# A change to a kernel

A Trainium2 kernel in raw Bass. Each change is traced through the code before it is run; then its result is given, and at the end why.

## The inputs

From the reference program:

~~~python
kernel_name = 'mk_sandwich_d1_jaxref_r8_a41854'
_drawn_inputs = setup_inputs
def setup_inputs(seed: int=0):
    np.random.seed(seed)
    _w = jnp.asarray
    def _L0_attn_setup():
        import jax, jax.numpy as jnp
        import numpy as np
        from jax import lax
        D_MODEL = 128
        STATE_DIM = 64
        BATCH = 4
        SEQ_LEN = 1024
        def _cayley_eigenvalues(a_params, n):
            half = n // 2
            a_full = jnp.zeros((n,), dtype=a_params.dtype)
            a_full = a_full.at[1:half + 1].set(a_params)
            a_full = a_full.at[half + 1:].set(-a_params[::-1][:n - half - 1])
            a_hat = jnp.fft.fft(a_full)
            omega = jnp.imag(a_hat)
            ones = jnp.ones_like(omega)
            num = lax.complex(ones, -omega)
            den = lax.complex(ones, omega)
            return num / den
        key = jax.random.key(seed)
        k1, k2, k3, k4 = jax.random.split(key, 4)
        u = jax.random.normal(k1, (BATCH, SEQ_LEN, D_MODEL), dtype=jnp.float32)
        a_params = jax.random.normal(k2, (STATE_DIM // 2,), dtype=jnp.float32) * 0.1
        B_w = jax.random.normal(k3, (STATE_DIM, D_MODEL), dtype=jnp.float32) / np.sqrt(D_MODEL)
        C_w = jax.random.normal(k4, (D_MODEL, STATE_DIM), dtype=jnp.float32) / np.sqrt(STATE_DIM)
        D = jnp.ones((D_MODEL,), dtype=jnp.float32)
        return {'u': u, 'a_params': a_params, 'B_w': B_w, 'C_w': C_w, 'D': D}
    _L0_attn_in = _L0_attn_setup()
    def _L0_ffn_setup():
        import jax, jax.numpy as jnp
        import numpy as np
        B, S, H = (2, 128, 128)
        E, F = (8, 512)
        GATE_TEMP = 0.1
        key = jax.random.key(seed)
        ks = jax.random.split(key, 6)
        s_h = 1.0 / np.sqrt(H)
        s_f = 1.0 / np.sqrt(F)
        return {'hidden_states': jax.random.normal(ks[0], (B, S, H), dtype=jnp.float32), 'w_router': jax.random.normal(ks[1], (H, E), dtype=jnp.float32) * s_h, 'w_gating': jax.random.normal(ks[2], (H, E), dtype=jnp.float32) * s_h, 'w_gate': jax.random.normal(ks[3], (E, H, F), dtype=jnp.float32) * s_h, 'w_up': jax.random.normal(ks[4], (E, H, F), dtype=jnp.float32) * s_h, 'w_down': jax.random.normal(ks[5], (E, F, H), dtype=jnp.float32) * s_f}
    _L0_ffn_in = _L0_ffn_setup()
    _d = {'L0_attn_u': _L0_attn_in['u'], 'L0_attn_a_params': _L0_attn_in['a_params'], 'L0_attn_B_w': _L0_attn_in['B_w'], 'L0_attn_C_w': _L0_attn_in['C_w'], 'L0_attn_D': _L0_attn_in['D'], 'L0_ffn_w_router': _L0_ffn_in['w_router'], 'L0_ffn_w_gating': _L0_ffn_in['w_gating'], 'L0_ffn_w_gate': _L0_ffn_in['w_gate'], 'L0_ffn_w_up': _L0_ffn_in['w_up'], 'L0_ffn_w_down': _L0_ffn_in['w_down']}
    _x0 = _d['L0_attn_u']
    _d['L0_attn_u'] = jax.random.normal(jax.random.fold_in(jax.random.key(seed), 1), (16, 512, 128), dtype=_x0.dtype)
    del _x0
    return _d
def setup_inputs(seed=0):
    import zlib
    import numpy as np
    out = dict(_drawn_inputs(seed))
    spreads = {'L0_attn_D': (1.0, 0.2)}
    factors = {}
    for name, (base, spread) in spreads.items():
        noise = np.random.default_rng([zlib.crc32(name.encode()), seed]).standard_normal(out[name].shape)
        drawn = base * np.exp(spread * noise) if base else spread * noise
        out[name] = jnp.asarray(drawn.astype(out[name].dtype))
    for name, factor in factors.items():
        out[name] = (out[name] * factor).astype(out[name].dtype)
    return out
~~~

## The kernel

This version passes the check below. Parts that the changes do not touch are left out, as marked.

~~~python
from contextlib import ExitStack
import numpy as np
import concourse.bass as bass
from concourse import mybir
P = 128
NCHUNK, SEQ, D = 16, 512, 128
NT = SEQ // P
NS = 64
E, F = 8, 512
NB = F // P
UNITS = E * NB
WCOLS = 3 * F
LAG = 3
RING = 4
GATE_SHARP = 10.0
AHEAD = 4
PIECES = WCOLS // F
TENSOR_AT = {"turn_cw": 4, "turn_x": 5, "bu": 9, "c": 15, "turn_y": 16, "turn_xe": 26,
             "logits": 27}
SCALAR_AT = {"cw_t": 3, "hi_x": 8, "du": 8, "hi_w": 13, "fin_a": 19, "fin_b": 20, "z_a": 18, "z_b": 18,
             "norm_a": 24, "norm_b": 25, "hi_xe": 26, "silus": 28}
VECTOR_AT = {"weights": 1, "stats_x": 1, "var_x": 2, "norm_x": 3, "lo_x": 7, "enter": 8, "scan": 9,
# ... lines 23 to 25 left out
GPSIMD_AT = {"rstd_x": 2, "fin_rstd": 15, "fin_add": 21, "rstd_y": 16, "residual": 18, "rstd_x1": 22}
LN_EPS = 1e-5
MIX_EPS = 1e-9
HALF = SEQ // 2
WARM = (13, 3, 6, 18, 3)
SPLIT_BEFORE = (8, 10)
SMALL = 32
PROJ = P + D + 2 * E
FIN_STORED = 16 * (D // SMALL)
X1S = 3
POOL_LO = (1, 3)
def on_pool(k):
    return k % 4 in POOL_LO
N_POOL_LO = sum(on_pool(k) for k in range(UNITS))
N_DVE_LO = UNITS - N_POOL_LO
def lo_count(k):
    return sum(on_pool(j) == on_pool(k) for j in range(k + 1))
def build(nc, x_in, proj_in, a_in, sines_in, d_in, wgate_in, wup_in, wdown_in, out):
    f32, f32r = mybir.dt.float32, mybir.dt.float32r
    ALU, ACT, AX = mybir.AluOpType, mybir.ActivationFunctionType, mybir.AxisListType
    x_tok = x_in.rearrange("b (j p) d -> b p j d", p=P)
    out_tok = out.rearrange("b (j p) d -> b p j d", p=P)
    wdown_v = wdown_in.rearrange("e (b p) h -> e p b h", p=P)
    out_dram = nc.dram_tensor("out_scratch", [SEQ, D], f32, kind="Internal").ap()
    cw_dram = nc.dram_tensor("cw_scratch", [2, E * NT, P], f32, kind="Internal").ap()
    with ExitStack() as ctx:
        def sb(name, shape, dt=f32):
            return ctx.enter_context(nc.sbuf_tensor(name, shape, dt))
        def ps(name):
            return ctx.enter_context(nc.psum_tensor(name, [P, SEQ], f32))
        def sem(name):
            return ctx.enter_context(nc.semaphore(name))
        ident = sb("ident", [P, P])
# ... lines 59 to 68 left out
        cw_b = sb("cw_b", [P, 4, SEQ])
        y_part = sb("y_part", [P, 2, SEQ])
        acc = sb("acc", [P, 2, SEQ])
# ... lines 72 to 76 left out
        x1 = sb("x1", [P, X1S, NT, D])
        o_sb = sb("o_sb", [P, NT, D])
# ... lines 79 to 94 left out
        stats2, mv2 = sb("stats2", [P, NT, 6]), sb("mv2", [P, NT, 2])
        var_eps2, rstd2, shift2 = sb("var_eps2", [P, NT]), sb("rstd2", [P, NT]), sb("shift2", [P, NT])
        g_ps, u_ps = [ps("g0"), ps("g1")], [ps("u0"), ps("u1")]
        y_ps = [ps("y0"), ps("y1")]
        m_ps = ps("m_ps")
        n_ps = ps("n_ps")
        angle_loaded, x_loaded, small_loaded, out_free = sem("angle_loaded"), sem("x_loaded"), sem("small_loaded"), sem("out_free")
        w_loaded = [sem("w_loaded0"), sem("w_loaded1")]
        w_hi_done, w_lo_done = sem("w_hi_done"), sem("w_lo_done")
        const_ready = sem("const_ready")
        proj_split, omega_ready, trig_link, trig_ready = sem("proj_split"), sem("omega_ready"), sem("trig_link"), sem("trig_ready")
        cw_stored, cw_spread = sem("cw_stored"), [sem(f"cw_spread{i}") for i in range(4)]
        mix_link = sem("mix_link")
        soft_link = sem("soft_link")
        var_ready, rstd_ready = sem("var_ready"), sem("rstd_ready")
        xn_ready, xn_turned = sem("xn_ready"), sem("xn_turned")
        act_hi_ready, act_lo_ready, du_ready = sem("act_hi_ready"), sem("act_lo_ready"), sem("du_ready")
        bu_ready, w_ready, mixed_ready, y_ready = sem("bu_ready"), sem("w_ready"), sem("mixed_ready"), sem("y_ready")
        y_turned, shift_ready, z_ready, x1_ready = sem("y_turned"), sem("shift_ready"), sem("z_ready"), sem("x1_ready")
        x1_shift_ready = sem("x1_shift_ready")
        xe_turned, xe_hi_ready, xe_lo_ready = sem("xe_turned"), sem("xe_hi_ready"), sem("xe_lo_ready")
        logits_ready, raw_read, lg_ready, silus_ready = sem("logits_ready"), sem("raw_read"), sem("lg_ready"), sem("silus_ready")
        cw_ready, cw_turned, cw_t_ready = sem("cw_ready"), sem("cw_turned"), sem("cw_t_ready")
        xn_tile, z_tile, x1_tile, fin_tile = sem("xn_tile"), sem("z_tile"), sem("x1_tile"), sem("fin_tile")
        w_half, act_hi_half, warmed = sem("w_half"), sem("act_hi_half"), sem("warmed")
        g_done, u_done, gate_ready, hid_ready = sem("g_done"), sem("u_done"), sem("gate_ready"), sem("hid_ready")
        hi_ready, lo_dve, lo_pool = sem("hi_ready"), sem("lo_dve"), sem("lo_pool")
        down_done, part_ready, part_added = sem("down_done"), sem("part_ready"), sem("part_added")
        fin_link, fin_turned, fin_var, fin_rstd = sem("fin_link"), sem("fin_turned"), sem("fin_var"), sem("fin_rstd")
        fin_stored, fin_loaded = sem("fin_stored"), sem("fin_loaded")
        fin_shift, fin_z, fin_ready = sem("fin_shift"), sem("fin_z"), sem("fin_ready")
        MIX_LINKS, SOFT_LINKS, FIN_LINKS, ADDS = 11, 8, 3, E - 1
        def for_chunks(body):
            for c in range(NCHUNK):
                body(c, c % 2, c == 0, c == NCHUNK - 1)
        block = ctx.enter_context(nc.Block())
        @block.sync
        def _(sp):
            def load_x(c):
                sp.dma_start(x_sb[:], x_tok[c]).then_inc(x_loaded, 16)
            def load_expert(e):
                if e >= 2:
                    sp.wait_ge(w_lo_done, PIECES * (e - 1))
                s = e % 2
                sp.dma_start(stage[:, s, 0:F], wgate_in[e]).then_inc(w_loaded[s], 16)
                sp.dma_start(stage[:, s, F:2 * F], wup_in[e]).then_inc(w_loaded[s], 16)
                sp.dma_start(stage[:, s, 2 * F:].rearrange("p (b h) -> p b h", b=NB),
                             wdown_v[e]).then_inc(w_loaded[s], 16)
            def store_cw(c, par):
                sp.wait_ge(cw_t_ready, c + 1)
                sp.dma_start(cw_dram[par], cw_t[:]).then_inc(cw_stored, 16)
            def spread_cw(c, par, e, first):
                if e == 0:
                    sp.wait_ge(cw_stored, 16 * (c + 1))
                if not (first and e < 4):
                    sp.wait_ge(part_ready, E * c + e - 3)
                row = cw_dram[par, e * NT:(e + 1) * NT, :].rearrange("j p -> (j p)")
                row = row.rearrange("(a t) -> a t", a=1).broadcast_to([P, SEQ])
                sp.dma_start(cw_b[:, e % 4, :], row).then_inc(cw_spread[e % 4], 16)
            def turn_blocks(c):
                sp.wait_ge(fin_turned, c + 1)
                if c > 0:
                    sp.wait_ge(fin_loaded, 16 * c)
                blocks = out_dram.rearrange("(b c) (a r) -> a c b r", c=SMALL, r=SMALL)
                for a in range(D // SMALL):
                    sp.dma_start(blocks[a], acc_t[a * SMALL:(a + 1) * SMALL, :].rearrange("c (b r) -> c b r", r=SMALL)
                                 ).then_inc(fin_stored, 16)
            def load_blocks(c):
                sp.wait_ge(fin_stored, FIN_STORED * (c + 1))
                if c > 0:
                    sp.wait_ge(fin_z, c)
                sp.dma_start(ffn[:], out_dram.rearrange("(j p) d -> p j d", p=P)).then_inc(fin_loaded, 16)
            def store_out(c):
                sp.wait_ge(fin_ready, c + 1)
                sp.dma_start(out_tok[c], o_sb[:]).then_inc(out_free, 16)
            sp.dma_start(a_col[:], a_in).then_inc(angle_loaded, 16)
            sp.dma_start(sines[:], sines_in).then_inc(angle_loaded, 16)
            load_x(0)
            sp.dma_start(proj[:], proj_in).then_inc(small_loaded, 16)
            sp.dma_start(d_col[:], d_in).then_inc(small_loaded, 16)
            for e in range(AHEAD + 2):
                load_expert(e)
            def body(c, par, first, last):
                if not last:
                    sp.wait_ge(x1_ready, c + 1)
                    load_x(c + 1)
                store_cw(c, par)
                for e in range(E):
                    spread_cw(c, par, e, first)
                    if e == 3 and not first:
                        turn_blocks(c - 1)
                        load_blocks(c - 1)
                    if e == E - 1 and not first:
                        store_out(c - 1)
                    if first and e + AHEAD + 2 < E:
                        load_expert(e + AHEAD + 2)
            for_chunks(body)
            store_out(NCHUNK - 1)
            sp.wait_ge(out_free, 16 * (NCHUNK + 1))
            sp.wait_ge(cw_stored, 16 * NCHUNK)
        @block.tensor
        def _(pe):
            def exact(dst, w_h, w_l, x_h, x_l, start=True, stop=True):
                nc.tensor.matmul(dst, w_h, x_h, start=start, stop=False)
                nc.tensor.matmul(dst, w_h, x_l, start=False, stop=False)
                return nc.tensor.matmul(dst, w_l, x_h, start=False, stop=stop)
            def turn(dst, src):
                for j in range(NT):
                    last = nc.tensor.transpose(dst[:, j * P:(j + 1) * P], src(j), ident[:])
                return last
            def turn_tiles(n):
                for j in range(NT):
                    if j < NT - 1:
                        pe.wait_ge(xn_tile, (NT - 1) * n + j + 1)
                    else:
                        pe.wait_ge(xn_ready, n + 1)
                    last = nc.tensor.transpose(n_ps[:, j * P:(j + 1) * P], xn[:, j, :], ident[:])
                return last
            def keep_warm(n):
                for i in range(n):
                    last = nc.tensor.matmul(y_ps[1][:, 0:2 * P].rearrange("p (a b) -> p a b", a=2), ident[:],
                                            ident[:].unsqueeze(1).broadcast_to([P, 2, P]), start=True, stop=True)
                return last
            def mix_turn_x(c):
                pe.wait_ge(xn_ready, 2 * c + 1)
                pe.wait_ge(cw_t_ready, c)
                turn(n_ps, lambda j: xn[:, j, :]).then_inc(xn_turned, 1)
            def mix_bu(c, prologue=False):
                if prologue:
                    pe.wait_ge(trig_link, 1)
                else:
                    pe.wait_ge(raw_read, c)
                pe.wait_ge(act_hi_ready, 2 * c + 1)
                pe.wait_ge(act_lo_ready, 2 * c + 1)
                exact(m_ps[:], proj_hi[:, 0:P], proj_lo[:, 0:P], act_hi[:], act_lo[:]).then_inc(bu_ready, 1)
            def mix_c(c):
                pe.wait_ge(act_hi_ready, 2 * c + 2)
                pe.wait_ge(act_lo_ready, 2 * c + 2)
                exact(m_ps[:], proj_hi[:, P:P + D], proj_lo[:, P:P + D], act_hi[:], act_lo[:]).then_inc(mixed_ready, 1)
            def mix_turn_y(c, first):
                pe.wait_ge(y_ready, c + 1)
                turn(n_ps, lambda j: y_sb[:, j * P:(j + 1) * P]).then_inc(y_turned, 1)
            def mix_turn_xe(c):
                pe.wait_ge(xn_ready, 2 * c + 2)
                turn(n_ps, lambda j: xn[:, j, :]).then_inc(xe_turned, 1)
            def mix_logits(c, par):
                pe.wait_ge(xe_hi_ready, c + 1)
                pe.wait_ge(xe_lo_ready, c + 1)
                for j in range(NT):
                    t, at = slice(j * P, (j + 1) * P), 4 * E * j
                    nc.tensor.matmul(m_ps[:, at:at + 4 * E], xe_hi[:, par, t], router[:], start=True, stop=False)
                    last = nc.tensor.matmul(m_ps[:, at:at + 2 * E], xe_lo[:, par, t], router[:, 0, :], start=False, stop=True)
                last.then_inc(logits_ready, 1)
            def mix_turn_cw(c):
                pe.wait_ge(cw_ready, c + 1)
                nc.tensor.transpose(n_ps[:, 0:P], cw_pad[:], ident[:]).then_inc(cw_turned, 1)
            def turn_out_last(c, par):
                pe.wait_ge(part_added, ADDS * (c + 1))
                pe.wait_ge(cw_t_ready, c + 1)
                turn(n_ps, lambda j: acc[:, par, j * P:(j + 1) * P]).then_inc(fin_turned, 1)
            def gate_up(c, par, k, first):
                e, b, buf = k // NB, k % NB, k % 2
                if first and b == 0:
                    pe.wait_ge(w_lo_done, PIECES * (e + 1))
                for dst, off, used, done in ((g_ps[buf], 0, gate_ready, g_done), (u_ps[buf], F, hid_ready, u_done)):
                    if not (first and k < 2):
                        pe.wait_ge(used, UNITS * c + k - 1)
                    cols = slice(off + b * P, off + (b + 1) * P)
                    exact(dst[:], w_hi[:, e, cols], w_lo[:, e, cols], xe_hi[:, par, :],
                          xe_lo[:, par, :]).then_inc(done, 1)
            def down(c, k, first, last_unit=False):
                e, b = k // NB, k % NB
                pe.wait_ge(hi_ready, UNITS * c + k + 1)
                if last_unit:
                    pe.wait_ge(lo_dve, N_DVE_LO * NCHUNK + on_pool(k))
                elif on_pool(k):
                    pe.wait_ge(lo_pool, N_POOL_LO * c + lo_count(k))
                else:
                    pe.wait_ge(lo_dve, N_DVE_LO * c + lo_count(k))
                if b == 0 and first and e == 1:
                    pe.wait_ge(warmed, 1)
                if b == 0 and not (first and e < 2):
                    pe.wait_ge(part_ready, E * c + e - 1)
                cols = slice(2 * F + b * D, 2 * F + (b + 1) * D)
                last = exact(y_ps[e % 2][:], w_hi[:, e, cols], w_lo[:, e, cols],
                             hid_hi[:, k % RING, :], hid_lo[:, k % RING, :], start=b == 0, stop=b == NB - 1)
                last.then_inc(down_done, 1)
            pe.wait_ge(angle_loaded, 32)
            nc.tensor.matmul(m_ps[:, 0:1], sines[:], a_col[:], start=True, stop=True).then_inc(omega_ready, 1)
            pe.wait_ge(const_ready, 4)
            keep_warm(WARM[0])
# ... lines 286 to 326 left out
        def _(act):
            def round_piece(e, i):
                if i == 0:
                    act.wait_ge(w_loaded[e % 2], 48 * (e // 2 + 1))
                cols = slice(i * F, (i + 1) * F)
                nc.scalar.activation(w_hi[:, e, cols], stage[:, e % 2, cols], ACT.Copy).then_inc(w_hi_done, 1)
            def mix_hi_x(c):
                act.wait_ge(xn_turned, c + 1)
                nc.scalar.activation(act_hi[:], n_ps[:], ACT.Copy).then_inc(act_hi_ready, 1)
            def mix_du(c):
                nc.scalar.activation(y_sb[:], n_ps[:], ACT.Copy, scale=d_col[:]).then_inc(du_ready, 1)
            def mix_hi_w(c):
                act.wait_ge(w_ready, c + 1)
                nc.scalar.activation(act_hi[:], v_sb[:], ACT.Copy).then_inc(act_hi_ready, 1)
            def mix_z(c, tiles):
                if tiles[0] == 0:
                    act.wait_ge(shift_ready, c + 1)
                for j in tiles:
                    last = nc.scalar.activation(z_sb[:, j, :], n_ps[:, j * P:(j + 1) * P], ACT.Identity,
                                                bias=shift[:, j:j + 1], scale=rstd[:, j:j + 1])
                if tiles[-1] == NT - 1:
                    last.then_inc(z_ready, 1)
            def mix_norm_x1(c, tiles):
                if tiles[0] == 0:
                    act.wait_ge(x1_shift_ready, c)
                for j in tiles:
                    last = nc.scalar.activation(xn[:, j, :], x1[:, c % X1S, j, :], ACT.Identity,
                                                bias=shift[:, j:j + 1], scale=rstd[:, j:j + 1])
                if tiles[-1] == NT - 1:
                    last.then_inc(xn_ready, 1)
            def mix_hi_xe(c, par):
                act.wait_ge(xe_turned, c + 1)
                nc.scalar.activation(xe_hi[:, par, :], n_ps[:], ACT.Copy).then_inc(xe_hi_ready, 1)
            def mix_silus(c):
                act.wait_ge(lg_ready, c + 1)
                nc.scalar.activation(e_neg[:], lg[:], ACT.Silu, bias=-1.0)
                nc.scalar.activation(e_pos[:], lg[:], ACT.Silu, bias=1.0, scale=-1.0).then_inc(silus_ready, 1)
            def mix_cw_t(c, first):
                act.wait_ge(cw_turned, c + 1)
                if not first:
                    act.wait_ge(cw_stored, 16 * c)
                nc.scalar.activation(cw_t[:], n_ps[0:E * NT, 0:P], ACT.Copy).then_inc(cw_t_ready, 1)
            def fin_scale(c, tiles):
                if tiles[0] == 0:
                    act.wait_ge(fin_shift, c + 1)
                    act.wait_ge(out_free, 16 * (c + 1))
                for j in tiles:
                    last = nc.scalar.activation(o_sb[:, j, :], ffn[:, j, :], ACT.Identity,
                                                bias=shift2[:, j:j + 1], scale=rstd2[:, j:j + 1])
                if tiles[-1] == NT - 1:
                    last.then_inc(fin_z, 1)
            def silu(c, k, first):
                act.wait_ge(g_done, UNITS * c + k + 1)
                if not (first and k < 2):
                    act.wait_ge(hid_ready, UNITS * c + k - 1)
                nc.scalar.activation(gate[:, k % 2, :], g_ps[k % 2][:], ACT.Silu).then_inc(gate_ready, 1)
            def hid_high(c, k, first):
                act.wait_ge(hid_ready, UNITS * c + k + 1)
                if not (first and k < RING):
                    act.wait_ge(down_done, UNITS * c + k + 1 - RING)
                nc.scalar.activation(hid_hi[:, k % RING, :], hid[:, k % RING, :], ACT.Copy).then_inc(hi_ready, 1)
            act.wait_ge(const_ready, 4)
# ... lines 389 to 396 left out
            act.wait_ge(w_half, 1)
            nc.scalar.activation(act_hi[:, 0:HALF], v_sb[:, 0:HALF], ACT.Copy).then_inc(act_hi_half, 1)
            act.wait_ge(w_ready, 1)
            nc.scalar.activation(act_hi[:, HALF:], v_sb[:, HALF:], ACT.Copy).then_inc(act_hi_ready, 1)
            for n in range(2 * PIECES, AHEAD * PIECES):
                round_piece(n // PIECES, n % PIECES)
            act.wait_ge(shift_ready, 1)
            for j in range(NT):
                nc.scalar.activation(z_sb[:, j, :], n_ps[:, j * P:(j + 1) * P], ACT.Identity, bias=shift[:, j:j + 1],
                                     scale=rstd[:, j:j + 1]).then_inc(z_tile if j < NT - 1 else z_ready, 1)
            mix_hi_xe(0, 0)
            def body(c, par, first, last):
# ... lines 409 to 427 left out
                        if k == SCALAR_AT["z_a"]:
                            mix_z(c + 1, (0, 1))
                        if k == SCALAR_AT["z_b"]:
                            mix_z(c + 1, (2, 3))
                        if k == SCALAR_AT["norm_a"]:
                            mix_norm_x1(c + 1, (0, 1))
                        if k == SCALAR_AT["norm_b"]:
                            mix_norm_x1(c + 1, (2, 3))
                        if k == SCALAR_AT["hi_xe"]:
                            mix_hi_xe(c + 1, 1 - par)
                        if k == SCALAR_AT["silus"]:
                            mix_silus(c + 1)
                    if not first:
                        if k == SCALAR_AT["fin_a"]:
                            fin_scale(c - 1, (0, 1))
                        if k == SCALAR_AT["fin_b"]:
                            fin_scale(c - 1, (2, 3))
            for_chunks(body)
            hid_high(NCHUNK - 1, UNITS - 1, False)
            act.wait_ge(fin_shift, NCHUNK)
            act.wait_ge(out_free, 16 * NCHUNK)
            for j in range(NT):
                nc.scalar.activation(o_sb[:, j, :], n_ps[:, j * P:(j + 1) * P], ACT.Identity, bias=shift2[:, j:j + 1],
                                     scale=rstd2[:, j:j + 1]).then_inc(fin_tile if j < NT - 1 else fin_z, 1)
        @block.vector
        def _(dve):
            def measure(src, st, link):
                for j in range(NT):
                    last = nc.vector.bn_stats(st[:, j, :], src(j))
                last.then_inc(link, 1)
            def mean_var_1(st, m, ve, link, at):
                dve.wait_ge(link, at + 1)
                nc.vector.tensor_tensor(m[:], st[:, :, 1:3], st[:, :, 4:6], ALU.add)
                nc.vector.tensor_tensor(ve[:], st[:, :, 1], st[:, :, 4], ALU.subtract).then_inc(link, 1)
            def mean_var_2(m, ve, link, at):
                dve.wait_ge(link, at + 2)
                nc.vector.tensor_tensor(m[:], m[:], pair_mean[:], ALU.mult)
                nc.vector.scalar_tensor_tensor(out=ve[:], in0=ve[:], scalar=0.25, in1=ve[:], op0=ALU.mult,
                                               op1=ALU.mult).then_inc(link, 1)
            def mean_var_3(m, ve, link, at):
                dve.wait_ge(link, at + 3)
                return nc.vector.scalar_tensor_tensor(out=ve[:], in0=m[:, :, 1], scalar=LN_EPS, in1=ve[:],
                                                      op0=ALU.add, op1=ALU.add)
            def mean_var(st, m, ve, link, at):
                mean_var_1(st, m, ve, link, at)
                mean_var_2(m, ve, link, at)
                return mean_var_3(m, ve, link, at)
            def normalise(dst, src):
                for j in range(NT):
                    last = nc.vector.tensor_scalar(dst[:, j, :], src(j), mv[:, j, 0:1], rstd[:, j:j + 1],
                                                   ALU.subtract, ALU.mult)
                return last
            def shifts(dst, m, r):
                return nc.vector.scalar_tensor_tensor(out=dst[:], in0=m[:, :, 0], scalar=-1.0, in1=r[:],
                                                      op0=ALU.mult, op1=ALU.mult)
            def mix_stats_x(c):
                dve.wait_ge(x_loaded, 16 * (c + 1))
                measure(lambda j: x_sb[:, j, :], stats, mix_link)
            def mix_var(c, n):
                at = MIX_LINKS * c + (0, 5, 8)[n - 1]
                mean_var(stats, mv, var_eps, mix_link, at).then_inc(var_ready, 1)
            def mix_norm_x(c):
                dve.wait_ge(rstd_ready, 3 * c + 1)
                normalise(xn, lambda j: x_sb[:, j, :]).then_inc(xn_ready, 1)
            def mix_lo_x(c):
                dve.wait_ge(du_ready, c + 1)
                nc.vector.tensor_tensor(act_lo[:], n_ps[:], act_hi[:].bitcast(f32), ALU.subtract).then_inc(act_lo_ready, 1)
            def mix_enter(c):
                dve.wait_ge(bu_ready, c + 1)
                nc.vector.tensor_tensor(v_sb[:], m_ps[:], trig[:], ALU.mult).then_inc(mix_link, 1)
            def mix_scan(c):
                dve.wait_ge(mix_link, MIX_LINKS * c + 4)
                nc.vector.tensor_tensor_scan(sum_sb[:], v_sb[:], v_sb[:], 0.0, ALU.add, ALU.bypass).then_inc(mix_link, 1)
            def mix_leave(c):
                dve.wait_ge(mix_link, MIX_LINKS * c + 5)
                nc.vector.tensor_tensor(v_sb[:], sum_sb[:], trig[:], ALU.mult).then_inc(w_ready, 1)
            def mix_lo_w(c):
                dve.wait_ge(w_ready, c + 1)
                dve.wait_ge(act_hi_ready, 2 * c + 2)
                nc.vector.tensor_tensor(act_lo[:], v_sb[:], act_hi[:].bitcast(f32), ALU.subtract).then_inc(act_lo_ready, 1)
            def mix_y(c):
                dve.wait_ge(mixed_ready, c + 1)
                nc.vector.tensor_tensor(y_sb[:], m_ps[:], y_sb[:], ALU.add).then_inc(y_ready, 1)
            def mix_stats_y(c):
                dve.wait_ge(y_turned, c + 1)
                measure(lambda j: n_ps[:, j * P:(j + 1) * P], stats, mix_link)
            def mix_shift(c):
                dve.wait_ge(rstd_ready, 3 * c + 2)
                shifts(shift, mv, rstd).then_inc(shift_ready, 1)
            def mix_stats_x1(c, par):
                dve.wait_ge(x1_ready, c + 1)
                measure(lambda j: x1[:, c % X1S, j, :], stats, mix_link)
            def mix_shift_x1(c):
                dve.wait_ge(rstd_ready, 3 * c + 3)
                shifts(shift, mv, rstd).then_inc(x1_shift_ready, 1)
            def mix_lo_xe(c, par):
                dve.wait_ge(xe_hi_ready, c + 1)
                nc.vector.tensor_tensor(xe_lo[:, par, :], n_ps[:], xe_hi[:, par, :].bitcast(f32), ALU.subtract).then_inc(xe_lo_ready, 1)
            def groups(t):
                return t[:].rearrange("p j r e -> p (j r) e")
            def wide(t, n):
                return t.unsqueeze(2).broadcast_to([P, t.shape[1], n])
            def mix_softmax_in(c):
# ... lines 531 to 533 left out
                nc.vector.tensor_reduce(out=lg[:].rearrange("p j r e -> p j (r e)"),
                                        in_=m_ps[:, 0:NT * 4 * E].rearrange("p (j h q) -> p j q h", j=NT, h=2),
                                        op=ALU.add, axis=AX.X).then_inc(raw_read, 1)
                dve.wait_ge(raw_read, c + 1)
                nc.vector.tensor_reduce(out=gmax[:].rearrange(pair), in_=groups(lg), op=ALU.max,
                                        axis=AX.X).then_inc(soft_link, 1)
                dve.wait_ge(soft_link, at + 1)
                nc.vector.tensor_tensor(groups(lg), groups(lg), wide(gmax[:].rearrange(pair), E),
                                        ALU.subtract).then_inc(soft_link, 1)
                dve.wait_ge(soft_link, at + 2)
                nc.vector.tensor_tensor(lg[:], lg[:], sharp[:], ALU.mult).then_inc(lg_ready, 1)
            def mix_exps(c):
                at = SOFT_LINKS * c + 2
                dve.wait_ge(silus_ready, c + 1)
                nc.vector.reciprocal(e_pos[:], e_pos[:]).then_inc(soft_link, 1)
                dve.wait_ge(soft_link, at + 1)
                nc.vector.scalar_tensor_tensor(out=groups(lg), in0=groups(e_neg), scalar=-1.0, in1=groups(e_pos),
                                               op0=ALU.mult, op1=ALU.mult).then_inc(soft_link, 1)
            def mix_products(c):
                at = SOFT_LINKS * c + 4
                dve.wait_ge(soft_link, at)
                nc.vector.tensor_tensor(pr[:], lg[:, :, 0, :], lg[:, :, 1, :], ALU.mult)
                nc.vector.tensor_reduce(out=gsum[:].rearrange("p j r -> p (j r)"), in_=groups(lg), op=ALU.add,
                                        axis=AX.X).then_inc(soft_link, 1)
                dve.wait_ge(soft_link, at + 1)
                nc.vector.tensor_reduce(out=psum_[:], in_=pr[:], op=ALU.add, axis=AX.X)
                nc.vector.tensor_tensor(den[:], gsum[:, :, 0], gsum[:, :, 1], ALU.mult).then_inc(soft_link, 1)
            def mix_weights(c):
                at = SOFT_LINKS * c + 6
                dve.wait_ge(soft_link, at)
                nc.vector.scalar_tensor_tensor(out=den[:], in0=den[:], scalar=MIX_EPS, in1=psum_[:],
                                               op0=ALU.mult, op1=ALU.add).then_inc(soft_link, 1)
                dve.wait_ge(soft_link, at + 1)
                nc.vector.reciprocal(den[:], den[:]).then_inc(soft_link, 1)
                dve.wait_ge(soft_link, at + 2)
                nc.vector.tensor_tensor(cw_pad[:, 0:E * NT].rearrange("p (e j) -> p j e", j=NT), pr[:],
                                        wide(den[:], E), ALU.mult).then_inc(cw_ready, 1)
            def fin_turn(c, par):
                dve.wait_ge(part_added, ADDS * (c + 1))
                if c > 0:
                    dve.wait_ge(fin_stored, FIN_STORED * c)
                nc.vector.transpose(acc_t[:], acc[:, par, :]).then_inc(fin_turned, 1)
            def fin_stats(c):
                dve.wait_ge(fin_loaded, 16 * (c + 1))
                measure(lambda j: ffn[:, j, :], stats2, fin_link)
            def fin_stats_last(c):
                dve.wait_ge(fin_turned, c + 1)
                measure(lambda j: n_ps[:, j * P:(j + 1) * P], stats2, fin_link)
            def fin_mean_var(c):
                mean_var(stats2, mv2, var_eps2, fin_link, FIN_LINKS * c).then_inc(fin_var, 1)
            def fin_shifts(c):
                dve.wait_ge(fin_rstd, c + 1)
                shifts(shift2, mv2, rstd2).then_inc(fin_shift, 1)
            def hidden(c, k, first):
                dve.wait_ge(gate_ready, UNITS * c + k + 1)
                dve.wait_ge(u_done, UNITS * c + k + 1)
                if not (first and k < RING):
                    cc, kk = (c, k - RING) if k >= RING else (c - 1, k - RING + UNITS)
                    if on_pool(kk):
                        dve.wait_ge(lo_pool, N_POOL_LO * cc + lo_count(kk))
                    else:
                        dve.wait_ge(lo_dve, N_DVE_LO * cc + lo_count(kk))
                nc.vector.tensor_tensor(hid[:, k % RING, :], gate[:, k % 2, :], u_ps[k % 2][:], ALU.mult).then_inc(hid_ready, 1)
            def hid_low(c, k, first, last_unit=False):
                if on_pool(k) and not last_unit:
                    return
                dve.wait_ge(hi_ready, UNITS * c + k + 1)
                nc.vector.tensor_tensor(hid_lo[:, k % RING, :], hid[:, k % RING, :], hid_hi[:, k % RING, :].bitcast(f32),
                                        ALU.subtract).then_inc(lo_dve, 1)
            def weigh(c, par, e, first):
                dve.wait_ge(down_done, UNITS * c + NB * (e + 1))
                dve.wait_ge(cw_spread[e % 4], 16 * (2 * c + e // 4 + 1))
                if e > 0 and not (first and e < 3):
                    dve.wait_ge(part_added, ADDS * c + max(e - 2, 0))
                dst = acc[:, par, :] if e == 0 else y_part[:, e % 2, :]
                nc.vector.tensor_tensor(dst, y_ps[e % 2][:], cw_b[:, e % 4, :], ALU.mult).then_inc(part_ready, 1)
            links = [0]
            def then(ins, *meanwhile):
                links[0] += 1
                ins.then_inc(trig_link, 1)
                for step in meanwhile:
                    step()
                dve.wait_ge(trig_link, links[0])
            w, w2, r, norm = (ang[:, i:i + 1] for i in range(4))
            nc.vector.memset(half[:], -0.5).then_inc(out_free, 16)
            nc.vector.memset(pair_mean[:, :, 0], 0.5)
            nc.vector.memset(pair_mean[:, :, 1], 1.0 / D)
# ... lines 621 to 637 left out
            def unit(n, *meanwhile):
                co, si = low[:, 0, n:n + 1], low[:, 1, n:n + 1]
                then(nc.vector.tensor_tensor(norm, si, si, ALU.mult), *meanwhile[0:1])
                then(nc.vector.scalar_tensor_tensor(out=norm, in0=co, scalar=co, in1=norm, op0=ALU.mult,
                                                    op1=ALU.add), *meanwhile[1:2])
                then(nc.vector.tensor_scalar(norm, norm, -0.5, 1.5, ALU.mult, ALU.add), *meanwhile[2:3])
                then(nc.vector.tensor_scalar(low[:, :, n:n + 1], low[:, :, n:n + 1], norm, None, ALU.mult))
            unit(1, lambda: mean_var_1(stats, mv, var_eps, mix_link, 0), lambda: mean_var_2(mv, var_eps, mix_link, 0),
                 lambda: mean_var_3(mv, var_eps, mix_link, 0).then_inc(var_ready, 1))
            n = 1
            while n < SMALL:
# ... lines 649 to 665 left out
            while n < SEQ:
                old, new = slice(0, n), slice(n, 2 * n)
                if n == SEQ // 2:
                    then(nc.vector.tensor_scalar(v_cos[:, old], slope[:, old], si, None, ALU.mult))
                    nc.vector.scalar_tensor_tensor(out=trig[:, new], in0=trig[:, old], scalar=co, in1=v_cos[:, old],
                                                   op0=ALU.mult, op1=ALU.add).then_inc(trig_ready, 1)
                    break
                co2, si2 = high[:, 0, level:level + 1], high[:, 1, level:level + 1]
# ... lines 674 to 698 left out
            nc.vector.tensor_tensor(act_lo[:, HALF:], v_sb[:, HALF:], act_hi[:, HALF:].bitcast(f32),
                                    ALU.subtract).then_inc(act_lo_ready, 1)
            mix_y(0)
            mix_stats_y(0)
            mix_var(0, 2)
            mix_shift(0)
            for j in range(NT + 1):
                if j < NT:
# ... lines 707 to 710 left out
                    nc.vector.tensor_tensor(x1[:, 0, j, :], x_sb[:, j, :], z_sb[:, j, :],
                                            ALU.add).then_inc(x1_tile if j < NT - 1 else x1_ready, 1)
                if j > 0:
                    if j < NT:
# ... lines 715 to 721 left out
            for j in range(NT):
                nc.vector.tensor_scalar(xn[:, j, :], x1[:, 0, j, :], mv[:, j, 0:1], rstd[:, j:j + 1], ALU.subtract,
                                        ALU.mult).then_inc(xn_tile if j < NT - 1 else xn_ready, 1)
            mix_lo_xe(0, 0)
            def body(c, par, first, last):
# ... lines 727 to 773 left out
                            mix_shift_x1(c + 1)
                        if k == VECTOR_AT["lo_xe"]:
                            mix_lo_xe(c + 1, 1 - par)
                        if k == VECTOR_AT["softmax"]:
                            mix_softmax_in(c + 1)
                        if k == VECTOR_AT["exps"]:
                            mix_exps(c + 1)
                        if k == VECTOR_AT["products"]:
                            mix_products(c + 1)
                    if not first:
                        if k == VECTOR_AT["fin_turn"]:
                            fin_turn(c - 1, 1 - par)
                        if k == VECTOR_AT["fin_stats"]:
                            fin_stats(c - 1)
                        if k == VECTOR_AT["fin_var"]:
                            fin_mean_var(c - 1)
                        if k == VECTOR_AT["fin_shift"]:
                            fin_shifts(c - 1)
            for_chunks(body)
            hid_low(NCHUNK - 1, UNITS - 1, False, last_unit=True)
            weigh(NCHUNK - 1, (NCHUNK - 1) % 2, E - 2, False)
            weigh(NCHUNK - 1, (NCHUNK - 1) % 2, E - 1, False)
            dve.wait_ge(part_ready, E * NCHUNK)
            dve.wait_ge(part_added, ADDS * NCHUNK - 1)
            end = (NCHUNK - 1) % 2
            nc.vector.tensor_tensor(acc[:, end, :], acc[:, end, :], y_part[:, (E - 1) % 2, :],
                                    ALU.add).then_inc(part_added, 1)
            fin_stats_last(NCHUNK - 1)
            fin_mean_var(NCHUNK - 1)
            fin_shifts(NCHUNK - 1)
            for j in range(NT):
                if j < NT - 1:
                    dve.wait_ge(fin_tile, j + 1)
                else:
                    dve.wait_ge(fin_z, NCHUNK)
                last = nc.vector.tensor_tensor(o_sb[:, j, :], x1[:, (NCHUNK - 1) % X1S, j, :], o_sb[:, j, :], ALU.add)
            last.then_inc(fin_ready, 1)
        @block.gpsimd
        def _(pool):
            def split_piece(e, i):
                pool.wait_ge(w_hi_done, PIECES * e + i + 1)
                cols = slice(i * F, (i + 1) * F)
                nc.gpsimd.tensor_tensor(w_lo[:, e, cols], stage[:, e % 2, cols], w_hi[:, e, cols].bitcast(f32),
                                        ALU.subtract).then_inc(w_lo_done, 1)
            def mix_rstd(c, n):
                pool.wait_ge(var_ready, 3 * c + n)
                nc.gpsimd.tensor_tensor(rstd[:], var_eps[:], half[:], ALU.pow).then_inc(rstd_ready, 1)
            def mix_residual(c, par):
                pool.wait_ge(z_ready, c + 1)
                nc.gpsimd.tensor_tensor(x1[:, c % X1S], x_sb[:], z_sb[:], ALU.add).then_inc(x1_ready, 1)
            def fin_rsqrt(c):
                pool.wait_ge(fin_var, c + 1)
                nc.gpsimd.tensor_tensor(rstd2[:], var_eps2[:], half[:], ALU.pow).then_inc(fin_rstd, 1)
            def fin_residual(c, par):
                pool.wait_ge(fin_z, c + 1)
                nc.gpsimd.tensor_tensor(o_sb[:], x1[:, c % X1S], o_sb[:], ALU.add).then_inc(fin_ready, 1)
            def hid_low(c, k, first):
                if not on_pool(k):
                    return
                pool.wait_ge(hi_ready, UNITS * c + k + 1)
                nc.gpsimd.tensor_tensor(hid_lo[:, k % RING, :], hid[:, k % RING, :], hid_hi[:, k % RING, :].bitcast(f32),
                                        ALU.subtract).then_inc(lo_pool, 1)
            def add_part(c, par, e):
                pool.wait_ge(part_ready, E * c + e + 1)
                if e > 1:
                    pool.wait_ge(part_added, ADDS * c + e - 1)
                nc.gpsimd.tensor_tensor(acc[:, par, :], acc[:, par, :], y_part[:, e % 2, :], ALU.add).then_inc(part_added, 1)
            nc.gpsimd.memset(ident[:], 0.0).then_inc(const_ready, 1)
            pool.wait_ge(const_ready, 2)
            nc.gpsimd.affine_select(out=ident[:], in_=ident[:], compare_op=ALU.not_equal, fill=1.0, base=0,
# ... lines 844 to 846 left out
            for j in range(NT):
                nc.gpsimd.tensor_scalar(xn[:, j, :], x_sb[:, j, :], mv[:, j, 0:1], rstd[:, j:j + 1], ALU.subtract,
                                        ALU.mult).then_inc(xn_tile if j < NT - 1 else xn_ready, 1)
            pool.wait_ge(proj_split, 1)
            nc.gpsimd.tensor_tensor(router[:, 1, :], proj[:, P + D:], router[:, 0, :].bitcast(f32), ALU.subtract)
            nc.gpsimd.tensor_tensor(proj_lo[:], proj[:, 0:P + D], proj_hi[:].bitcast(f32),
                                    ALU.subtract).then_inc(proj_split, 1)
            start = 0
            for norm, end in ((2, SPLIT_BEFORE[0]), (3, SPLIT_BEFORE[1]), (None, AHEAD * PIECES)):
# ... lines 856 to 889 left out
def sine_rows():
    m = np.arange(NS)
    source = np.where(m <= NS // 2, m - 1, NS - m)
    sign = np.where(m <= NS // 2, 1.0, -1.0) * (m > 0)
    wave = -np.sin(2.0 * np.pi * ((m[:, None] * m[None, :]) % NS) / NS)
    rows = np.zeros((NS // 2, NS))
    for i in range(1, NS):
        rows[source[i]] += sign[i] * wave[i]
    return np.concatenate([rows, rows], axis=1).astype(np.float32)
def kernel(L0_attn_u, L0_attn_a_params, L0_attn_B_w, L0_attn_C_w, L0_attn_D, L0_ffn_w_router, L0_ffn_w_gating,
# ... lines 900 to 915 left out
    args = [nc.dram_tensor(n, a.shape, mybir.dt.from_np(a.dtype), kind="ExternalInput").ap() for n, a in arrays.items()]
    args.append(nc.dram_tensor("x_out", (NCHUNK, SEQ, D), mybir.dt.float32, kind="ExternalOutput").ap())
# ... lines 918 to 920 left out
~~~

## The check

Each version is built for the chip and then run in the instruction-level simulator with its race detector on. The run must end, and the outputs must be finite and agree with the reference within bounds. A version can fail by a data race, a semaphore race, a deadlock, NaN or inf, wrong values, a read of memory that it has not written, or a refusal by the build. The simulator fills memory that was never written with NaN and refuses most reads of bytes that still belong to an earlier tile.

## Change 1, to the kernel above

~~~diff
--- before.py
+++ after.py
@@ -120,6 +120,7 @@
         g_done, u_done, gate_ready, hid_ready = sem("g_done"), sem("u_done"), sem("gate_ready"), sem("hid_ready")
         hi_ready, lo_dve, lo_pool = sem("hi_ready"), sem("lo_dve"), sem("lo_pool")
         down_done, part_ready, part_added = sem("down_done"), sem("part_ready"), sem("part_added")
+        end_link, end_half, end_half_turned, end_pair = sem("end_link"), sem("end_half"), sem("end_half_turned"), sem("end_pair")
         fin_link, fin_turned, fin_var, fin_rstd = sem("fin_link"), sem("fin_turned"), sem("fin_var"), sem("fin_rstd")
         fin_stored, fin_loaded = sem("fin_stored"), sem("fin_loaded")
         fin_shift, fin_z, fin_ready = sem("fin_shift"), sem("fin_z"), sem("fin_ready")
@@ -189,8 +190,11 @@
                     if first and e + AHEAD + 2 < E:
                         load_expert(e + AHEAD + 2)
             for_chunks(body)
-            store_out(NCHUNK - 1)
-            sp.wait_ge(out_free, 16 * (NCHUNK + 1))
+            sp.wait_ge(end_pair, 1)
+            sp.dma_start(out_tok[NCHUNK - 1][:, 0:NT // 2], o_sb[:, 0:NT // 2]).then_inc(out_free, 16)
+            sp.wait_ge(fin_ready, NCHUNK)
+            sp.dma_start(out_tok[NCHUNK - 1][:, NT // 2:], o_sb[:, NT // 2:]).then_inc(out_free, 16)
+            sp.wait_ge(out_free, 16 * (NCHUNK + 2))
             sp.wait_ge(cw_stored, 16 * NCHUNK)
         @block.tensor
         def _(pe):
@@ -249,9 +253,13 @@
                 pe.wait_ge(cw_ready, c + 1)
                 nc.tensor.transpose(n_ps[:, 0:P], cw_pad[:], ident[:]).then_inc(cw_turned, 1)
             def turn_out_last(c, par):
+                pe.wait_ge(cw_t_ready, c + 1)
+                pe.wait_ge(end_half, 1)
+                nc.tensor.transpose(n_ps[:, 0:P], acc[:, par, 0:P], ident[:])
+                nc.tensor.transpose(n_ps[:, P:2 * P], acc[:, par, P:2 * P], ident[:]).then_inc(end_half_turned, 1)
                 pe.wait_ge(part_added, ADDS * (c + 1))
-                pe.wait_ge(cw_t_ready, c + 1)
-                turn(n_ps, lambda j: acc[:, par, j * P:(j + 1) * P]).then_inc(fin_turned, 1)
+                nc.tensor.transpose(m_ps[:, 0:P], acc[:, par, 2 * P:3 * P], ident[:])
+                nc.tensor.transpose(m_ps[:, P:2 * P], acc[:, par, 3 * P:], ident[:]).then_inc(fin_turned, 1)
             def gate_up(c, par, k, first):
                 e, b, buf = k // NB, k % NB, k % 2
                 if first and b == 0:
@@ -446,9 +454,10 @@
             hid_high(NCHUNK - 1, UNITS - 1, False)
             act.wait_ge(fin_shift, NCHUNK)
             act.wait_ge(out_free, 16 * NCHUNK)
-            for j in range(NT):
-                nc.scalar.activation(o_sb[:, j, :], n_ps[:, j * P:(j + 1) * P], ACT.Identity, bias=shift2[:, j:j + 1],
-                                     scale=rstd2[:, j:j + 1]).then_inc(fin_tile if j < NT - 1 else fin_z, 1)
+            for j in range(NT - 1):
+                src = n_ps[:, j * P:(j + 1) * P] if j < NT // 2 else m_ps[:, 0:P]
+                nc.scalar.activation(o_sb[:, j, :], src, ACT.Identity, bias=shift2[:, j:j + 1],
+                                     scale=rstd2[:, j:j + 1]).then_inc(fin_tile, 1)
         @block.vector
         def _(dve):
             def measure(src, st, link):
@@ -576,9 +585,13 @@
             def fin_stats(c):
                 dve.wait_ge(fin_loaded, 16 * (c + 1))
                 measure(lambda j: ffn[:, j, :], stats2, fin_link)
-            def fin_stats_last(c):
-                dve.wait_ge(fin_turned, c + 1)
-                measure(lambda j: n_ps[:, j * P:(j + 1) * P], stats2, fin_link)
+            def fin_stats_last():
+                dve.wait_ge(end_half_turned, 1)
+                nc.vector.bn_stats(stats2[:, 0, :], n_ps[:, 0:P])
+                nc.vector.bn_stats(stats2[:, 1, :], n_ps[:, P:2 * P])
+                dve.wait_ge(fin_turned, NCHUNK)
+                nc.vector.bn_stats(stats2[:, 2, :], m_ps[:, 0:P])
+                nc.vector.bn_stats(stats2[:, 3, :], m_ps[:, P:2 * P]).then_inc(fin_link, 1)
             def fin_mean_var(c):
                 mean_var(stats2, mv2, var_eps2, fin_link, FIN_LINKS * c).then_inc(fin_var, 1)
             def fin_shifts(c):
@@ -792,21 +805,35 @@
             for_chunks(body)
             hid_low(NCHUNK - 1, UNITS - 1, False, last_unit=True)
             weigh(NCHUNK - 1, (NCHUNK - 1) % 2, E - 2, False)
-            weigh(NCHUNK - 1, (NCHUNK - 1) % 2, E - 1, False)
+            end = (NCHUNK - 1) % 2
+            dve.wait_ge(down_done, UNITS * NCHUNK)
+            dve.wait_ge(cw_spread[(E - 1) % 4], 16 * (2 * NCHUNK))
+            dve.wait_ge(part_added, ADDS * (NCHUNK - 1) + E - 3)
+            nc.vector.tensor_tensor(y_part[:, (E - 1) % 2, 0:HALF], y_ps[(E - 1) % 2][:, 0:HALF],
+                                    cw_b[:, (E - 1) % 4, 0:HALF], ALU.mult).then_inc(end_link, 1)
+            nc.vector.tensor_tensor(y_part[:, (E - 1) % 2, HALF:], y_ps[(E - 1) % 2][:, HALF:],
+                                    cw_b[:, (E - 1) % 4, HALF:], ALU.mult).then_inc(part_ready, 1)
+            dve.wait_ge(part_added, ADDS * NCHUNK - 1)
+            dve.wait_ge(end_link, 1)
+            nc.vector.tensor_tensor(acc[:, end, 0:HALF], acc[:, end, 0:HALF], y_part[:, (E - 1) % 2, 0:HALF],
+                                    ALU.add).then_inc(end_half, 1)
             dve.wait_ge(part_ready, E * NCHUNK)
-            dve.wait_ge(part_added, ADDS * NCHUNK - 1)
-            end = (NCHUNK - 1) % 2
-            nc.vector.tensor_tensor(acc[:, end, :], acc[:, end, :], y_part[:, (E - 1) % 2, :],
+            nc.vector.tensor_tensor(acc[:, end, HALF:], acc[:, end, HALF:], y_part[:, (E - 1) % 2, HALF:],
                                     ALU.add).then_inc(part_added, 1)
-            fin_stats_last(NCHUNK - 1)
+            fin_stats_last()
             fin_mean_var(NCHUNK - 1)
             fin_shifts(NCHUNK - 1)
-            for j in range(NT):
-                if j < NT - 1:
-                    dve.wait_ge(fin_tile, j + 1)
-                else:
-                    dve.wait_ge(fin_z, NCHUNK)
+            dve.wait_ge(out_free, 16 * NCHUNK)
+            nc.vector.tensor_scalar(o_sb[:, NT - 1, :], m_ps[:, P:2 * P], mv2[:, NT - 1, 0:1], rstd2[:, NT - 1:NT],
+                                    ALU.subtract, ALU.mult).then_inc(end_link, 1)
+            for j in range(NT - 1):
+                dve.wait_ge(fin_tile, j + 1)
                 last = nc.vector.tensor_tensor(o_sb[:, j, :], x1[:, (NCHUNK - 1) % X1S, j, :], o_sb[:, j, :], ALU.add)
+                if j == NT // 2 - 1:
+                    last.then_inc(end_pair, 1)
+                    dve.wait_ge(end_link, 2)
+                    nc.vector.tensor_tensor(o_sb[:, NT - 1, :], x1[:, (NCHUNK - 1) % X1S, NT - 1, :], o_sb[:, NT - 1, :],
+                                            ALU.add)
             last.then_inc(fin_ready, 1)
         @block.gpsimd
         def _(pool):
~~~

### Trace

1. Hunks in order.
 - Semaphores `end_link, end_half, end_half_turned, end_pair` are added.
 - The SP tail makes two half stores of `o_sb`, and the final `out_free` target rises by 16.
 - `turn_out_last` turns tiles 0 and 1 into `n_ps` after `end_half`, and tiles 2 and 3 into `m_ps` columns 0:256.
 - The ACT tail scales tiles 0 to 2, with tile 2 read from `m_ps[:, 0:P]`. It no longer increments `fin_z`.
 - `fin_stats_last` reads `n_ps` and then `m_ps`.
 - The DVE tail writes the last `weigh` and the last add in halves. It scales tile 3 itself, then adds tiles in the order 0, 1, 3, 2.

2. Do the constants of the inlined `weigh` match the removed call? With c=15 and e=7, `UNITS * c + NB * (e + 1)` is 480+32=512, and `UNITS * NCHUNK` is 512. The spread wait was 16*(30+1+1)=512, and `16 * (2 * NCHUNK)` is 512. The part wait was 105+5=110, and `ADDS * (NCHUNK - 1) + E - 3` is 110. All three agree. The last frees `y_part[:, 1]` from the pool's e=5 add.

3. Halves and links. The first multiply raises `end_link` to 1, and the second raises `part_ready` to 128. The first add waits for `part_added` 111, which is 105 plus six pool adds, so the pool's last write of `acc` is behind it. It also waits for `end_link` 1, so its `y_part` half has landed. The second add waits for `part_ready` 128. Both same-engine read-after-writes therefore have a completion wait. The second add raises `part_added` to 112. That the pool leaves out e=7 of the last chunk is in omitted lines, but the old DVE wait of 111 already implied it.

4. PE. `end_half` 1 covers `acc[:, par, 0:256]`, exactly the two tiles turned. The DVE meanwhile writes columns 256:512, which are other bytes. Is `n_ps` free? The printed last chunk's last reader is `mix_cw_t(15)`, and `pe.wait_ge(cw_t_ready, c + 1)` asks for 16, now ahead of the first write.

 Is `m_ps` free? Its last earlier readers are DVE instructions for chunk 15's logits, and `part_added` 112 comes from the DVE after them on its FIFO queue. All the transposes are fp32 into fp32 PSUM and none accumulates. The call is left out; `par` must be 1, as it was for the old function.

5. PSUM between PE and DVE. While the DVE runs `bn_stats` on `n_ps`, the PE may write tiles 2 and 3. Those go to `m_ps`, a different bank. The DVE reads `m_ps` only after `fin_turned` 16. The first 15 increments come from `fin_turn` on the DVE. The PE's comes after `part_added` 112, a later DVE increment. The last `bn_stats` brings `fin_link` from 45 to 46, and `mean_var_1` waits for 45+1. The chain closes.

6. Does anyone still need the dropped sixteenth `fin_z`? `load_blocks(14)` waits for 14 and `fin_residual(14)` waits for 15. `fin_scale(0..14)` supplies 15. Only the replaced DVE loop asked for 16.

7. `out_free`. The memset of `half` gives 16 and `store_out(0..14)` gives 240, together 256 = `16 * NCHUNK`. Both ACT and the DVE wait for 256 before writing `o_sb`. Could a tail store meet either wait? The first store follows `end_pair`, which follows both waits: ACT's through `fin_tile`, the DVE's in program order. Two stores add 32, giving 288 = 16*18. Both may be in flight together, but the only wait after them is the full sum, so mixed partial increments mislead nobody.

8. Tile 3 on the DVE. `mv2[:, 3, 0:1]` holds the mean after the multiply by 0.5, and `mean_var_3`'s wait covers that write. `rstd2[:, 3:4]` is covered by `fin_rstd` inside `fin_shifts`. Both scalars are fp32 `[P,1]`, with one PSUM input and an SBUF output, which is legal. (x-mean)*rstd equals the scale-and-shift form. `end_link` becomes 2, and the add of tile 3 waits for 2.

9. Final adds. For j=0, 1, 2 the waits are `fin_tile` 1, 2, 3, and ACT gives exactly three. At j=1, `end_pair` follows the adds of tiles 0 and 1, and the SP stores `o_sb[:, 0:2]` while the DVE writes tiles 2 and 3. Is tile 3 finished at `fin_ready`? Its add has no increment, but the add of tile 2 is issued after it and carries `fin_ready`. The Trainium skill's VectorE page says the next operation does not start until the pipe empties. It warns that this gives no visibility to a following reader without a semaphore, but the reader here is a DMA behind the later instruction's completion, with a whole add in between. `fin_ready` goes from 15 to 16, and `store_out(14)` wanted 15.

10. Shared bank between ACT and DVE. After `fin_shift`, the DVE reads `m_ps[:, P:2 * P]` in `tensor_scalar`. ACT's third activation reads `m_ps[:, 0:P]`. Does anything order them? ACT waited only for `fin_shift` 16 and `out_free`, and the DVE waits for ACT only at `fin_tile` 1, after its own read. No semaphore orders the pair. Both are reads, so no bytes change. The Trainium skill's PSUM page counts read against read by two engines on one bank and quadrant as a collision, but only when both happen at once.

 How close are they? The DVE read is the next DVE instruction after `fin_shifts`: by the cost table 120+128 cycles at 0.96 GHz, about 260 ns. ACT must first run two activations on `n_ps`, each (172+128)/1.2 = 250 ns by the table or longer with two pointer operands, so its `m_ps` read begins around 500 ns or later. A delayed DVE could meet it; `out_free` 256 is waited on by both engines, so it delays both alike. The suspicion stays open as an ordering gap, with no overlap on the expected timing.

11. WAR on `shift2` and `rstd2`. `fin_scale(14)` reads both, and the pool's `fin_residual(14)` waits for `fin_z` 15. The placement of the pool's chunk-15 `fin_rsqrt` is left out, but the change does not touch it. Four extra semaphores keep the printed list under the 256 on the core, of which some are reserved.

12. Weighing. Values, counts and SBUF hazards close. The riskiest new access is the DVE's `m_ps` read beside ACT's tile 2 read. It is separated by the two preceding `n_ps` activations in time, not by a wait. A check that treats any two engines on one bank as a conflict without a semaphore would report a data race. A check on overlapping bytes with a writer, or on real overlap in time, would not. The forecast leans to a pass, with that bank pair as the main way to fail.

Verdict before the run: it passes the check (chance of passing: 64 in 100).

### Result

The version failed with a data race.

~~~text
PsumBankConflict: PSUM bank conflict (core 0): Activation READ(m_ps) and the earlier DVE READ(m_ps) both use PSUM bank 6, partitions 0-31, and nothing orders them: the earlier instruction is DVE instruction #1999 and engine Activation is only synchronized with DVE instructions through #1998.
Prior Instruction I-16479 : DVE TensorScalarPtr wait:S[out_free]>=256 out=[dt.float32@o_sb_set+384:[[512, 128], [1, 128]]] in=[dt.float32@m_ps_set+128:[[512, 128], [1, 128]], dt.float32@mv2_set+6:[[8, 128], [1, 1]], dt.float32@rstd2_set+3:[[4, 128], [1, 1]]] op0=AluOpType.subtract reverse0=False op1=AluOpType.mult reverse1=False apply_transpose=False is_tensor_scalar_addr=False is_scalar_tensor_tensor=False is_tensor_tensor_scan=False negate_second_output=False  update:S[end_link]++1
Current Instruction I-11623 : ACT Activation out=[dt.float32@o_sb_set+256:[[512, 128], [1, 128]]] in=[dt.float32@m_ps_set:[[512, 128], [1, 128]], dt.float32@shift2_set+2:[[4, 128], [1, 1]], dt.float32@rstd2_set+2:[[4, 128], [1, 1]], 0] func=ActivationFunctionType.Identity  update:S[fin_tile]++1
~~~

## Trying a fix

Step 10 found this gap: DVE's `tensor_scalar` (#1999) reads `m_ps` at +128 and ACT's tile 2 activation at +0, both in bank 6, with ACT synchronized only through #1998. The repair must order ACT's read after `end_link` 2, which #1999 already raises.

~~~diff
--- before.py
+++ after.py
@@ -456,4 +456,6 @@
             act.wait_ge(out_free, 16 * NCHUNK)
             for j in range(NT - 1):
+                if j == NT // 2:
+                    act.wait_ge(end_link, 2)
                 src = n_ps[:, j * P:(j + 1) * P] if j < NT // 2 else m_ps[:, 0:P]
                 nc.scalar.activation(o_sb[:, j, :], src, ACT.Identity, bias=shift2[:, j:j + 1],
~~~

`end_link` receives exactly two increments, so 2 means that the DVE read of `m_ps` has completed before ACT reads the bank. That DVE instruction comes before every `fin_tile` wait and needs nothing from the three activations, so no cycle arises. The DVE does not touch `m_ps` or `n_ps` afterwards. What remains is a fault hidden behind the first, such as the two `out_free` stores or a left-out line; a pass is expected. Chance of passing: 91 in 100.

The patched version passed the check.

The run confirms that one ACT wait on `end_link` 2 orders the pair; the patched version was not run on a chip. The patch cures the fault and keeps every part of the change. It gives up only the chance for ACT's tile 2 activation to overlap the DVE's tile 3 read. A DVE wait for `fin_tile` 3 before `tensor_scalar` would order them too, but would hold back `end_pair`.

## Why change 1 failed

The rule is the Trainium skill's PSUM page's: guard by bank and quadrant, since two engines there at once collide, reads and disjoint columns included. The check asks for order, whatever the expected timing. Before the change only ACT read PSUM after `fin_shift`; the DVE then touched SBUF alone. Harm on a chip needs real overlap, which the two earlier ACT activations make unlikely.

The trace in hindsight. Step 10 found the exact pair and stated "No semaphore orders the pair", then priced the gap in nanoseconds, and step 12 let that carry a pass. The check names a race detector without saying how it judges PSUM banks, but by the PSUM page's rule the unordered pair was a fault before the run.

Step 12 repeats the ordering gap as its main way to fail, and the run of the patched version showed no second fault. The recounted semaphore totals (110, 111, 112, 256, 288) hold. Step 9's unsignalled add of tile 3 stands unchanged in the patched version. The sentence that step 9 takes from the VectorE page is qualified there: a next operation that is not held starts earlier.

To carry over. When a change splits PSUM work between engines, list for each bank which engines read or write it after their last shared wait. Two engines in one bank and quadrant, reads included, need a semaphore chain, or separate banks or quadrants; a time estimate closes nothing in this check.
